# A change to a kernel

A Trainium2 kernel in raw Bass. Each change is traced through the code before it is run; then its result is given, and at the end why.

## The inputs

From the reference program:

~~~python
kernel_name = 'mk_seq_postln_d2_jaxref_r8_da7a6e'
~~~

The reference program's inputs, by name, type and shape:

~~~text
L0_attn_x: float32 [2, 2048, 128]
L0_attn_ln_g: float32 [128]
L0_attn_ln_b: float32 [128]
L0_attn_f_in_w: float32 [512, 128]
L0_attn_f_conv_w: float32 [256, 4]
L0_attn_f_conv_b: float32 [256]
L0_attn_f_xproj_w: float32 [96, 256]
L0_attn_f_dt_w: float32 [256, 64]
L0_attn_f_dt_b: float32 [256]
L0_attn_f_Alog: float32 [256, 16]
L0_attn_f_D: float32 [256]
L0_attn_f_out_w: float32 [128, 256]
L0_attn_b_in_w: float32 [512, 128]
L0_attn_b_conv_w: float32 [256, 4]
L0_attn_b_conv_b: float32 [256]
L0_attn_b_xproj_w: float32 [96, 256]
L0_attn_b_dt_w: float32 [256, 64]
L0_attn_b_dt_b: float32 [256]
L0_attn_b_Alog: float32 [256, 16]
L0_attn_b_D: float32 [256]
L0_attn_b_out_w: float32 [128, 256]
L0_ffn_router_w: float32 [128, 8]
L0_ffn_up_w: float32 [7, 128, 512]
L0_ffn_gate_w: float32 [7, 128, 512]
L0_ffn_down_w: float32 [7, 512, 128]
L0_ffn_shared_up_w: float32 [128, 512]
L0_ffn_shared_gate_w: float32 [128, 512]
L0_ffn_shared_down_w: float32 [512, 128]
L1_attn_w_qkv: float32 [128, 512]
L1_attn_b_qkv: float32 [512]
L1_attn_w_g: float32 [128, 256]
L1_attn_b_g: float32 [256]
L1_attn_w_p: float32 [256, 128]
L1_attn_b_p: float32 [128]
L1_ffn_Wr: float32 [8, 128]
L1_ffn_br: float32 [8]
L1_ffn_W1: float32 [8, 512, 128]
L1_ffn_b1: float32 [8, 512]
L1_ffn_W2: float32 [8, 128, 512]
L1_ffn_b2: float32 [8, 128]
~~~

## The kernel

This version passes the check below. Parts that the changes do not touch are left out, as marked.

~~~python
import concourse.bass as bass
from concourse import mybir
from contextlib import ExitStack
import numpy as np
F32, BF16, U32, I32 = mybir.dt.float32, mybir.dt.bfloat16, mybir.dt.uint32, mybir.dt.int32
ALU, ACT, AX = mybir.AluOpType, mybir.ActivationFunctionType, mybir.AxisListType
ds = bass.ds
P = 128
B, T, D = 2, 2048, 128
NT = B * T // P
TB = T // P
DI, NS, RK, TAPS = 256, 16, 64, 4
HALO = TAPS - 1
CH = 512
NCH = B * T // CH
HF = DI // P
FF, NE = 512, 8
FK = FF // P
ST = NT + NE - 1
GC = TB // 2
GT = NT // 2
SG = GT + NE - 1
NH, DK, DV = 8, 16, 32
EV = NH * DV
EPS = 1e-5
UNITS = 2 * NCH
# ... lines 27 to 33 stand in the diff
HQ = P // 2
SLOTS, DAS, BG = 4, 4, 2
HHS, HCS = 6, 4
LAG = 4
SPREAD = 0.7285826634011618
FACTORS = ((0.9233720474324719, 0.5983295270873473), (-0.5618955766453696, 1.062684925042419))
LN2 = 0.6931471805599453
W_U = 0
W_Z = W_U + TAPS * DI
W_X = W_Z + DI
W_DT = W_X + HF * P
W_O = W_DT + DI
W_CB = W_O + HF * D
W_DB = W_CB + HF
W_D = W_DB + HF
W_A = W_D + HF
W_N = W_A + HF * NS
RC_REV = 0
RC_RUN = RC_REV + NE
RC_MULT = RC_RUN + NE * NT
RC_ONE = RC_MULT + NT
RC_J = RC_ONE + NE
RC_RUN1 = RC_J + 2 * SG
RC_N = RC_RUN1 + NE * GT
def flat(t):
    return t.rearrange("p a c -> p (a c)")
def view(t, n, w, off=0):
    return t[:, off:off + n * w].rearrange("p (n w) -> p n w", n=n)
def by_batch(t):
    return t.rearrange("p (b c) d -> p b c d", b=B)
def build(nc, a, out):
    pe, v, act, g, sy = nc.tensor, nc.vector, nc.scalar, nc.gpsimd, nc.sync
    with ExitStack() as ctx:
        def sem(name):
            return ctx.enter_context(nc.semaphore(name))
        used = {}
        def unused(name):
            used[name] = used.get(name, 0) + 1
            return name if used[name] == 1 else f"{name}_{used[name]}"
        def sb(scope, name, shape, dt=F32):
            return scope.enter_context(nc.sbuf_tensor(unused(name), shape, dt))
        def bank(scope, name, n=1):
            return scope.enter_context(nc.psum_tensor(unused(name), [P, n * 512], F32))
        s_phase = sem("phase_done")
        phases = [0]
        def phase_end(done=(pe, v, act, g, sy)):
            phases[0] += len(done)
            for e in done:
                e.drain().then_inc(s_phase, 1)
            for e in (pe, v, act, g, sy):
                e.wait_ge(s_phase, phases[0])
        bx = sb(ctx, "residual", [P, NT, D])
        ident = sb(ctx, "ident", [P, P])
        number = sb(ctx, "number", [P, NT])
        eps = sb(ctx, "eps", [P, 1])
        rw0 = sb(ctx, "rw0", [P, 32])
        stats = sb(ctx, "stats", [P, NT, 6])
        moments = sb(ctx, "moments", [P, NT, 2])
        rstd = sb(ctx, "rstd", [P, NT])
        shift = sb(ctx, "shift", [P, NT])
        xsorted = [nc.dram_tensor(f"xsorted{layer}", (n * P, D + 1), F32, kind="Internal").ap() for layer, n in enumerate((ST, 2 * SG))]
        PADS = [(rows, first, min(first + 6 * P, n * P)) for rows, n in zip(xsorted, (ST, 2 * SG)) for first in range(0, n * P, 6 * P)]
        bcrows = nc.dram_tensor("bcrows", (UNITS, 2 * NS, CH), F32, kind="Internal").ap()
        ytoken = nc.dram_tensor("ytoken", ((NT + 2 * SG) * P, D), F32, kind="Internal").ap()
        s_x = [sem(f"x_in{k}") for k in range(4)]
        s_const, s_eps = sem("const_in"), sem("eps_and_halo_set")
        s_stats, s_mom, s_root = sem("tile_stats"), sem("moments_made"), sem("roots_made")
        s_rstd, s_shift = sem("rstd_made"), sem("shift_made")
        s_nv, s_ns, s_ng = sem("normed_by_vector"), sem("normed_by_scalar"), sem("normed_by_gpsimd")
        count = {"stats": 0, "mom": 0, "root": 0, "rstd": 0, "shift": 0, "nv": 0, "ns": 0, "ng": 0}
        def vector_stats(tiles):
            for t in tiles:
                v.bn_stats(stats[:, t, :], bx[:, t, :]).then_inc(s_stats, 1)
            count["stats"] += len(tiles)
        def vector_moments(tiles):
            v.wait_ge(s_stats, count["stats"])
            for t in tiles:
                i = v.bn_aggr(moments[:, t, :], stats[:, t, :])
            i.then_inc(s_mom, 1)
            count["mom"] += 1
# ... lines 114 to 153 left out
        def layer0_mamba():
# ... lines 155 to 173 left out
            with ExitStack() as k:
# ... lines 175 to 216 left out
                def pair_of(s):
                    return s // NS * len(PAIRS) + BY_P.index(s % NS) // 2
                def handed():
                    order = [("square", 0, f, h) for f in range(2) for h in range(HF)] + [("relu", 0, h) for h in range(HF)]
                    for s in range(STEPS):
                        m, n = s // NS, s % NS
                        if n in BY_P:
                            order += [("flow", pair_of(s), BY_P.index(n) % 2, j) for j in range(2)]
# ... lines 225 to 258 left out
                def made(by, s):
                    return s // NS * len(by) + (by.index(s % NS) if s % NS in by else len(by)) + 1
# ... lines 261 to 263 left out
                def scanned(s):
                    k = s % NS
                    return (turn["flow", pair_of(s), HF - 1, BY_P.index(k) % 2] if k in BY_P else turn["step", s, HF - 1]) + 1
                def by_vector(s):
                    return s % NS in BY_V
                def by_pe(s):
                    return s % NS in BY_P
# ... lines 271 to 277 left out
                def mamba_tensor():
# ... lines 279 to 350 left out
                    def spread_b(s):
                        m, n = s // NS, s % NS
                        if made(BY_V, s) >= 2:
                            pe.wait_ge(s_db, made(BY_V, s) - 1)
                        pe.wait_ge(s_turnk, min(turned_count(m, 2) + (1 if n - 2 > BT_AT else 0), turned_count(UNITS - 1, 2)))
                        pe.matmul(pb[:, :], sel[:, n:n + 1].broadcast_to([P, P]), crow[m % 2][:, :], start=True, stop=True).then_inc(s_b, 1)
                    def turn_b(m):
                        pe.wait_ge(s_crow, m + 1)
                        if m >= 1:
                            pe.wait_ge(s_db, before(BY_V, NS * (m - 1) + BT_AT + 2))
# ... lines 361 to 364 left out
                    def turn_dtu(m, h):
                        pe.wait_ge(s_dtu, m + 1)
                        if m >= 1:
                            pe.wait_ge(s_db, len(BY_V) * m)
# ... lines 369 to 372 left out
                    def inflow(s):
                        m, k, h = s // NS, pair_of(s), BY_P.index(s % NS) % 2
# ... lines 375 to 385 left out
                    def add_up(s):
# ... lines 387 to 393 left out
                        if n in DD_AT:
                            h, m = DD_AT.index(n), s // NS
# ... lines 396 to 439 left out
                    for s in range(STEPS):
# ... lines 441 to 443 left out
                        if s + 2 < STEPS and by_vector(s + 2):
                            spread_b(s + 2)
                        if s + 1 < STEPS and by_pe(s + 1) and n not in (10, 11):
# ... lines 447 to 464 left out
                    for s in range(STEPS - LAG, STEPS):
# ... lines 466 to 469 left out
                def mamba_scalar():
# ... lines 471 to 483 left out
                    def keep_rows(m):
                        act.wait_ge(s_xp, m + 1)
                        if m >= 2:
                            act.wait_ge(s_cout, 16 * (m - 1))
                            act.wait_ge(s_b, len(BY_V) * (m - 1))
# ... lines 489 to 558 left out
                    def decays(s):
# ... lines 560 to 564 left out
                        if by_pe(s):
                            k, h = pair_of(s), BY_P.index(n) % 2
                            for j in range(2):
                                q = 4 * k + 2 * h + j
                                if q >= DAS:
                                    k0, j0 = (q - DAS) // 4, (q - DAS) % 4
                                    act.wait_ge(s_taken, turn["flow", k0, j0 // 2, j0 % 2] + 1)
                                a = W_A + h * NS + PAIRS[k % len(PAIRS)][j]
                                act.activation(da[q % DAS][:, :], dt[m % 2][:, h, :], ACT.Exp, scale=wd[m % 2][:, a:a + 1]).then_inc(s_slot, 1)
                        else:
                            for h in range(HF):
                                i = turn["step", s, h]
                                act.wait_ge(s_taken, free(i))
                                act.activation(pa[i % SLOTS][:, :], dt[m % 2][:, h, :], ACT.Exp,
                                               scale=wd[m % 2][:, W_A + h * NS + n:W_A + h * NS + n + 1]).then_inc(s_slot, 1)
                    def keep_b(m):
                        act.wait_ge(s_turned, turned_count(m, 0))
                        if m >= 2:
                            act.wait_ge(s_dg, len(PAIRS) * (m - 1))
                        act.activation(bt[m % 2][:, :, :], view(pb, 4, P)[:, :, 0:NS], ACT.Identity).then_inc(s_turnk, 1)
                    def keep_dtu(m, h):
                        act.wait_ge(s_turned, turned_count(m, 1 + h))
                        act.activation(dtut[:, :, h * P:(h + 1) * P], view(pb, 4, P), ACT.Identity).then_inc(s_turnk, 1)
                    def keep_sum(m):
                        act.wait_ge(s_ysum, NS * (m + 1))
                        if m >= 1:
                            act.wait_ge(s_yback, HF * m)
                        act.activation(yt[:, :], py[:, :], ACT.Identity).then_inc(s_yt, 1)
                    def keep_state(s):
                        if not followed(s // NS):
                            return
                        act.wait_ge(s_taken, scanned(s))
                        act.activation(st[:, s // NS % 2, s % NS, :], hh[s % HHS][:, :, CH - 1], ACT.Identity).then_inc(s_st, 1)
                    def roots(tiles, made):
                        act.wait_ge(s_mom, made)
                        t = slice(tiles.start, tiles.stop)
                        act.activation(rstd[:, t], moments[:, t, 1], ACT.Sqrt, bias=eps[:, 0:1]).then_inc(s_root, 1)
                        count["root"] += 1
                    def keep_turned(e):
                        act.wait_ge(s_xturn, e + 1)
                        act.activation(turned_to(e), turn_bank(e), ACT.Identity, bias=lnp[:, 1:2], scale=lnp[:, 0:1]).then_inc(s_xt, 1)
                    def decay_rates(i):
                        act.wait_ge(s_w[i], 48)
                        act.activation(wd[i][:, W_A:W_N], wd[i][:, W_A:W_N], ACT.Exp).then_inc(s_wset, 1)
                    def d_times_u(m):
                        if m + 1 < UNITS:
                            act.wait_ge(s_slot, slot_count(turn["relu", m + 1, HF - 1]))
                        for h in range(HF):
                            i = act.activation(rx[:, h, :], uz[m % 2][:, h, :], ACT.Identity, scale=wd[m % 2][:, W_D + h:W_D + h + 1])
                        i.then_inc(s_wset, 1)
                    def first_silu(h):
                        act.wait_ge(s_pre, h + 1)
                        i = act.activation(uz[0][:, h, :], pre[:, h, :], ACT.Silu)
                        if h == HF - 1:
                            i.then_inc(s_uz, 1)
                    act.wait_ge(s_eps, 1)
                    act.activation(ab[:, 0, 0:1], eps[:, 0:1], ACT.Sqrt)
                    roots(range(0, 4), 1)
                    act.wait_ge(s_small, 96)
                    keep_turned(0)
                    decay_rates(0)
                    act.wait_ge(s_const, 16)
                    act.activation(ident2[:, :], ident[:, :], ACT.Identity, scale=2.0).then_inc(s_wset, 1)
                    roots(range(4, TB), 2)
                    keep_pre(0, 0)
                    first_silu(0)
                    keep_pre(0, 1)
                    first_silu(1)
                    roots(range(TB, NT), 3)
                    act.activation(ab[:, 0, 0:1], eps[:, 0:1], ACT.Sigmoid)
                    keep_rows(0)
                    first_abs(0)
                    first_abs(1)
                    sigmoid(0)
                    z_squared(0)
                    square(0, 0)
                    act.wait_ge(s_pre, 4)
                    square(0, 1)
                    relu_again(0)
                    keep_pre(1, 0)
                    keep_b(0)
                    decays(0)
# ... lines 647 to 653 stand in the diff
                            keep_b(s // NS + 1)
                        if s % NS < HF:
                            keep_dtu(s // NS, s % NS)
                        if s % NS == PAIRS[0][0] - 1:
                            decays(s + 2)
                        if s >= 2:
                            keep_state(s - 2)
                        if s == 1:
                            keep_pre(1, 1)
                        if s in (0, 2):
                            keep_turned(3 + s)
                            keep_turned(4 + s)
                        if s == 3:
                            keep_turned(7)
# ... lines 668 to 674 stand in the diff
                            if n == 1:
                                act.wait_ge(s_mom, mom0 + 6)
                                roots_to(0, pq)
                            if n == 6:
                                act.activation(xn[:, :, D], number[:, :], ACT.Identity).then_inc(s_ns, 1)
                                count["ns"] += 1
                                act.wait_ge(s_shift, shift0 + 1)
                            if 6 <= n < 12:
                                first = 4 * ORDER[n - 6]
                                scalar_normed(xn, range(first, first + 4))
                    keep_state(STEPS - 2)
                    keep_state(STEPS - 1)
                    act.wait_ge(s_mom, mom0 + 7)
                    roots_to(1, pq)
                    act.wait_ge(s_shift, shift0 + 2)
                    scalar_normed(xn, range(NT - 4, NT))
                    keep_sum(UNITS - 1)
                    collect(UNITS - 1)
                def mamba_vector():
                    def factor(m, f):
                        for h in range(HF):
                            i = turn["square", m, f, h]
                            v.wait_ge(s_slot, slot_count(i))
                            if f > 0:
                                v.wait_ge(s_taken, turn["square", m, f - 1, h] + 1)
                            v.scalar_tensor_tensor(dt[m % 2][:, h, :], pa[i % SLOTS][:, :], FACTORS[f][1],
                                                   ab[:, h, :] if f == 0 else dt[m % 2][:, h, :], ALU.add, ALU.mult).then_inc(s_taken, 1)
                    def finish(m):
                        for h in range(HF):
                            i = turn["relu", m, h]
                            v.wait_ge(s_slot, slot_count(i))
                            v.wait_ge(s_taken, turn["square", m, 1, h] + 1)
                            v.tensor_tensor(dt[m % 2][:, h, :], pa[i % SLOTS][:, :], dt[m % 2][:, h, :], ALU.add).then_inc(s_taken, 1)
                    def prep(m, n):
                        if m < UNITS:
                            if n in (10, 11):
                                factor(m, n - 10)
                            if n == 12:
                                finish(m)
                    def inflow(s):
                        m = s // NS
                        if s % NS == BY_V[0]:
                            v.wait_ge(s_dtu, m + 1)
                        v.wait_ge(s_b, made(BY_V, s))
                        if s >= HHS:
                            v.wait_ge(s_hc, s - HHS + 1)
                            v.wait_ge(s_st, kept_states(s - HHS))
                        v.tensor_tensor(hh[s % HHS][:, :, :], dtu[m % 2][:, :, :],
                                        pb[:, :].unsqueeze(1).broadcast_to([P, HF, CH]), ALU.mult).then_inc(s_db, 1)
                    def scan(s):
                        m, n = s // NS, s % NS
                        first = m // 2 % (NCH // B) == 0
                        if n == 0 and not first:
                            v.wait_ge(s_st, kept_states(NS * (m - 1) - 1))
                        if by_pe(s):
                            k, h = pair_of(s), BY_P.index(n) % 2
                            own = PAIRS[k % len(PAIRS)]
                            if h == 0 and NS * m + own[1] >= HHS:
                                v.wait_ge(s_hc, NS * m + own[1] - HHS + 1)
                                v.wait_ge(s_st, kept_states(NS * m + own[1] - HHS))
                            v.wait_ge(s_pin, 2 * k + h + 1)
                            for j, nj in enumerate(own):
                                i, q = turn["flow", k, h, j], 4 * k + 2 * h + j
                                v.wait_ge(s_slot, slot_count(i))
                                inflows = pa2[i // 2 % (SLOTS // 2)][:, j::2]
                                v.tensor_tensor_scan(hh[(NS * m + nj) % HHS][:, h, :], da[q % DAS][:, :], inflows,
                                                     0.0 if first else st[:, m % 2, nj, h:h + 1], ALU.mult, ALU.add).then_inc(s_taken, 1)
                        else:
                            if by_vector(s):
                                v.wait_ge(s_db, made(BY_V, s))
                            else:
                                v.wait_ge(s_gdb, made(BY_G, s))
                            for h in range(HF):
                                i = turn["step", s, h]
                                v.wait_ge(s_slot, slot_count(i))
                                v.tensor_tensor_scan(hh[s % HHS][:, h, :], pa[i % SLOTS][:, :], hh[s % HHS][:, h, :],
                                                     0.0 if first else st[:, m % 2, n, h:h + 1], ALU.mult, ALU.add).then_inc(s_taken, 1)
                    def gate(m):
                        if m >= 1:
                            v.wait_ge(s_op, m)
# ... lines 755 to 810 left out
                    rows(1)
                    rows(2)
                    v.wait_ge(s_small, 96)
                    keep_turned(1)
                    negated(0)
                    rows(3)
                    reciprocals(range(TB, NT), 3)
                    rows(4)
                    first_z(0)
                    taps(1)
                    first_z(1)
                    keep_turned(2)
                    factor(0, 0)
                    factor(0, 1)
                    finish(0)
                    first_dt_times_u()
                    for s in range(STEPS):
                        m, n = s // NS, s % NS
                        if s + 1 < STEPS and by_vector(s + 1):
                            inflow(s + 1)
                        scan(s)
                        if s == 6:
                            negated(1)
                        if n == 13 and m >= 1:
                            chunk_stats(m - 1)
                        if n == 14 and m >= 1 and is_second(m - 1):
                            t = tiles_of_chunk(m - 1)
                            vector_moments(range(t.start, t.stop))
                        if n == LAG + 1 and m >= 1:
                            gate(m - 1)
                        prep(m + 1, n)
                        if m == UNITS - 1:
                            if n == LAG:
                                shifts(0, pq)
                    shifts(1, pq)
                    gate(UNITS - 1)
                def mamba_gpsimd():
                    def dt_times_u(m):
                        g.wait_ge(s_taken, dt_count(m))
                        g.wait_ge(s_uz, m + 1)
                        if m >= 2:
                            g.wait_ge(s_db, len(BY_V) * (m - 1))
                            g.wait_ge(s_gdb, len(BY_G) * (m - 1))
                            g.wait_ge(s_turned, turned_count(m - 2, 2))
                        g.tensor_tensor(dtu[m % 2][:, :, :], dt[m % 2][:, :, :], uz[m % 2][:, 0:HF, :], ALU.mult).then_inc(s_dtu, 1)
                    def inflow(s):
                        m, i = s // NS, BY_G.index(s % NS)
                        if i == 0:
                            g.wait_ge(s_dtu, m + 1)
                        if i % BG == 0:
                            g.wait_ge(s_bin[i // BG], 16 * len(BY_G[i:i + BG]) * (m + 1))
                        if s >= HHS:
                            g.wait_ge(s_hc, s - HHS + 1)
                            g.wait_ge(s_st, kept_states(s - HHS))
                        g.tensor_tensor(hh[s % HHS][:, :, :], dtu[m % 2][:, :, :],
                                        bs[i // BG][:, i % BG, :].unsqueeze(1).broadcast_to([P, HF, CH]), ALU.mult).then_inc(s_gdb, 1)
                    def b_diagonals(k):
                        m, own = k // len(PAIRS), PAIRS[k % len(PAIRS)]
                        if k % len(PAIRS) == 0:
                            g.wait_ge(s_turnk, turned_count(m, 0))
                        if k >= DGS:
                            g.wait_ge(s_pin, 2 * (k - DGS) + 2)
                        columns = bt[m % 2][:, :, own[0]:own[1] + 1].rearrange("p t n -> p n t")
                        g.tensor_tensor(dg[k % DGS][:, :, :, :], eye2[:, :].unsqueeze(1).unsqueeze(1).broadcast_to([P, 2, 4, HQ]),
                                        columns.unsqueeze(3).broadcast_to([P, 2, 4, HQ]), ALU.mult).then_inc(s_dg, 1)
                    def times_c(s):
                        g.wait_ge(s_taken, scanned(s))
                        j = s // CG
                        if s % CG == 0:
                            g.wait_ge(s_cin[j % 2], 16 * (j // 2 + 1))
                        if s >= HCS:
                            g.wait_ge(s_ysum, s - HCS + 1)
                        g.tensor_tensor(hc[s % HCS][:, :, :], hh[s % HHS][:, :, :], cs[j % 2][:, s % CG, :].unsqueeze(1).broadcast_to([P, HF, CH]),
                                        ALU.mult).then_inc(s_hc, 1)
                    g.wait_ge(s_rstd, 3)
                    for e in (5, 6, 7):
                        for kt, t in enumerate(tiles_of_turn(e)):
                            g.tensor_scalar(turn_rows(e)[:, kt, :], bx[:, t, :], moments[:, t, 0:1], rstd[:, t:t + 1],
                                            ALU.subtract, ALU.mult).then_inc(s_ng, 1)
                        count["ng"] += 4
                    g.wait_ge(s_small, 96)
                    inflow(0)
                    b_diagonals(0)
                    inflow(1)
                    for s in range(STEPS):
                        m, n = s // NS, s % NS
                        if s + 3 < STEPS and (s + 3) % NS in BY_G and s + 3 > 1:
                            inflow(s + 3)
                        for k in range(1, UNITS * len(PAIRS)):
                            if s == NS * (k // len(PAIRS)) + PAIRS[k % len(PAIRS)][0] - 7:
                                b_diagonals(k)
                        times_c(s)
                        if n == 12 and m + 1 < UNITS:
                            dt_times_u(m + 1)
                def mamba_sync():
                    for q, t in enumerate((slice(0, 4), slice(4, TB), slice(TB, TB + 8), slice(TB + 8, NT))):
                        sy.dma_start(bx[:, t, :], a["x"][:, t, :]).then_inc(s_x[q], 16)
                        if q == 0:
                            sy.dma_start(ident[:, :], a["ident"]).then_inc(s_const, 16)
                        if q < 2:
                            weights, in_u = conv[q]
                            sy.dma_start(weights[:, :, :], a["conv_w"][:, q, :]).then_inc(s_w[q], 16)
                            sy.dma_start(in_u, a["in_u"][:, q, :]).then_inc(s_w[q], 16)
                            sy.dma_start(wd[q][:, W_Z:W_N], a["mamba_w"][:, q, :]).then_inc(s_w[q], 16)
                        if q == 0:
                            sy.dma_start(lnp[:, :], a["lnp"]).then_inc(s_small, 16)
                            sy.dma_start(keep[:, :], a["keep"]).then_inc(s_small, 16)
                            sy.dma_start(sel[:, :], a["sel"]).then_inc(s_small, 16)
                            sy.dma_start(number[:, :], a["number"]).then_inc(s_small, 16)
                            sy.dma_start(rw0[:, :], a["rw0"]).then_inc(s_small, 16)
                            sy.dma_start(eye2[:, :], a["eye2"]).then_inc(s_small, 16)
                    def rows_out(m):
                        sy.wait_ge(s_crow, m + 1)
                        sy.dma_start(bcrows[m], crow[m % 2][0:2 * NS, :]).then_inc(s_cout, 16)
                    def c_in(j):
                        m, r = j // (NS // CG), j % (NS // CG)
                        if r == 0:
                            sy.wait_ge(s_cout, 16 * (m + 1))
                        if j >= 2:
                            sy.wait_ge(s_hc, CG * (j - 1))
                        sy.dma_start(cs[j % 2][:, :, :], bcrows[m][NS + r * CG:NS + (r + 1) * CG, :].partition_broadcast(P)).then_inc(s_cin[j % 2], 16)
                    def b_in(m, r, part=slice(0, BG)):
                        own = BY_G[r * BG:(r + 1) * BG]
                        if r == 0:
                            sy.wait_ge(s_cout, 16 * (m + 1))
                        if m >= 1:
                            sy.wait_ge(s_gdb, made(BY_G, (m - 1) * NS + own[-1]))
                        for i, n in list(enumerate(own))[part]:
                            sy.dma_start(bs[r][:, i, :], bcrows[m][n, :].partition_broadcast(P)).then_inc(s_bin[r], 16)
                    rows_out(0)
                    b_in(0, 0)
                    c_in(0)
                    for m in range(UNITS):
                        if m >= 1:
                            rows, first, end = PADS[m - 1]
                            sy.dma_start(rows[first:end, :], a["pads"][first:end, :]).then_inc(s_pads, 16)
                        c_in(4 * m + 1)
                        c_in(4 * m + 2)
                        if m + 1 < UNITS:
                            rows_out(m + 1)
                            b_in(m + 1, 0)
                        c_in(4 * m + 3)
                        if m + 1 < UNITS:
                            c_in(4 * m + 4)
                mamba_tensor()
                mamba_sync()
                mamba_scalar()
                mamba_vector()
                mamba_gpsimd()
                phase_end()
        s_rt, s_re = sem("router_in"), sem("experts_in")
        s_shared = sem("shared_w_in")
        s_xsort, s_scat, s_ret = sem("sorted_in"), sem("scattered"), sem("returned")
        s_back = [sem(f"back_in{i}") for i in range(4)]
        s_back0 = sem("first_back_in")
        s_gturn, s_gxt = sem("x4_turned"), sem("x4_kept")
        s_glog, s_lt, s_lg = sem("logits_made_and_turned"), sem("turned_logits_kept"), sem("logits_kept")
        s_route, s_exps, s_hot, s_rank = sem("route_step"), sem("exps_made"), sem("hot_made"), sem("ranks_made")
        s_pos, s_expert, s_token = sem("positions_made"), sem("experts_known"), sem("tokens_known")
        s_sug, s_ssg, s_sht, s_sdn, s_sadd = (sem("shared_up_gate"), sem("shared_silu"), sem("shared_hidden"),
                                              sem("shared_down"), sem("shared_added"))
        s_tx, s_txt, s_ug, s_sg = sem("xs_turned"), sem("xs_kept"), sem("up_gate"), sem("silu_made")
        s_wup, s_wgate = sem("up_weights_kept"), sem("gate_weights_kept")
        s_ht, s_yo, s_ys = sem("hidden_made"), sem("y_made"), sem("y_kept")
        s_zero = sem("pad_zeroed")
        routed = {"route": 0}
# ... lines 977 to 987 left out
                before = sb(k, "before", [P, P], BF16)
# ... lines 989 to 1412 left out
        def layer1(rot, held, s_tab, s_rot, s_centre, xn, ysort0, factor2):
# ... lines 1414 to 1437 left out
            with ExitStack() as k:
# ... lines 1439 to 1473 left out
                before, every = sb(k, "before", [P, P], BF16), sb(k, "every", [P, P], BF16)
# ... lines 1475 to 1501 left out
                def ahead(c):
# ... lines 1503 to 1505 left out
                def spreads(c):
                    return sum((1 <= t <= TB) + (ahead(t) is not None) + (behind(t) is not None) for t in range(c + 1))
# ... lines 1508 to 1653 left out
                def turn_xs(j):
                    if j in HALVES:
                        h = HALVES.index(j)
# ... lines 1657 to 2053 left out
                def retention_vector():
# ... lines 2055 to 2097 left out
                    def inverse(c):
                        if c >= 1:
                            v.wait_ge(s_lr, c)
                        for chunk, s_made, at in ((ahead(c), s_imo, 0), (behind(c), s_omo, B)):
# ... lines 2102 to 2114 left out
                    def in_shift(c):
# ... lines 2116 to 2118 left out
                        v.scalar_tensor_tensor(ish[c % 2][:, :], means[:, :, ahead(c)], -1.0, lr[:, c, 0:B], ALU.mult, ALU.mult).then_inc(s_ish, 1)
# ... lines 2120 to 2459 left out
~~~

## The check

Each version is built for the chip and then run in the instruction-level simulator with its race detector on. The run must end, and the outputs must be finite and agree with the reference within bounds. A version can fail by a data race, a semaphore race, a deadlock, NaN or inf, wrong values, a read of memory that it has not written, or a refusal by the build. The simulator fills memory that was never written with NaN and refuses most reads of bytes that still belong to an earlier tile.

## Change 1, to the kernel above

~~~diff
--- before.py
+++ after.py
@@ -27,7 +27,7 @@
 STEPS = UNITS * NS
 CG = 4
 BY_G = (0, 1)
-BY_V = (4, 5, 6, 9, 10, 13)
+BY_V = (6, 9, 10, 13, 14, 15)
 BY_P = tuple(n for n in range(NS) if n not in BY_G + BY_V)
 PAIRS = tuple(BY_P[i:i + 2] for i in range(0, len(BY_P), 2))
 DGS = 3
@@ -647,7 +647,7 @@
                     for s in range(STEPS):
                         if s % NS == LAG and s >= NS:
                             keep_sum(s // NS - 1)
-                        ahead = s + 1 < STEPS and by_pe(s + 1) and BY_P.index((s + 1) % NS) % 2 and (s + 1) % NS < 10
+                        ahead = s + 1 < STEPS and by_pe(s + 1) and BY_P.index((s + 1) % NS) % 2 and (s + 1) % NS in (3, 8)
                         if s + 1 < STEPS and not ahead:
                             decays(s + 1)
                         if s % NS == BT_AT + 1 and s // NS + 1 < UNITS:
@@ -668,7 +668,7 @@
                         if s == 4:
                             decay_rates(1)
                         prep(s // NS + 1, s % NS)
-                        if s % NS == PAIRS[1][0] - 1:
+                        if s % NS == PAIRS[2][0] - 1:
                             decays(s + 2)
                         if s // NS == UNITS - 1:
                             n = s % NS
~~~

### Trace

1. The hunks, in order.
   - Hunk 1: `BY_V` becomes (6, 9, 10, 13, 14, 15). It feeds the derived `BY_P` and `PAIRS`, and so `pb`, `dg`, `da`, `pa`, `hh`, `s_db`, `s_dg`, `s_pin`, `s_slot` and `s_taken`.
   - Hunk 2: `ahead` in `mamba_scalar` selects n in (3, 8) instead of odd pair members below 10.
   - Hunk 3: the early `decays(s + 2)` is keyed on `PAIRS[2][0] - 1` instead of `PAIRS[1][0] - 1`.

2. Derived tables. Old `BY_P` = 2, 3, 7, 8, 11, 12, 14, 15, with pairs (2,3), (7,8), (11,12), (14,15). New `BY_P` = 2, 3, 4, 5, 7, 8, 11, 12, with pairs (2,3), (4,5), (7,8), (11,12). Both have 8 entries and 4 pairs, and `BY_V` still has 6, so `len(BY_V) * m` and `len(PAIRS) * (m - 1)` keep their values. Every pair is consecutive, so `own[0]:own[1] + 1` in `b_diagonals` still gives two columns.

3. Is every decay on the scalar engine issued exactly once? The odd members are 3, 5, 8 and 12. Steps 3 and 8 are skipped at s = 2 and 7. They are issued at s = 1 (`PAIRS[0][0] - 1`) and s = 6 (`PAIRS[2][0] - 1` = 7 - 1). Steps 5 and 12 fail the test `in (3, 8)`, so `decays(s + 1)` issues them. Order is 2, 3, 4, 5, 6, 7, 8 and so on, once each. Hunks 2 and 3 agree with each other.

4. Do slot pairs stay aligned for `pa2[i // 2 % (SLOTS // 2)]`? A flow takes two turns, a step takes HF = 2, and squares and relu come in twos, so a flow's first turn is even. The `da` index `q = 4*k + 2*h + j` runs 0..3 for each pair, and its wait names the flow four uses back through `turn`. This stays consistent.

5. Does `pb` survive vector steps 14 and 15? `spread_b(14)` issues at n = 12 and `spread_b(15)` at n = 13, each waiting `s_db` for `made(BY_V, s) - 1`. `turn_dtu(m, h)` waits `s_db` for `len(BY_V) * m`, which includes step 15 of the previous unit. The vector engine does `inflow(15)` at its n = 14, needing `s_hc` only for step 9, so no cycle shows there. The next unit's first spread, step 6, comes at n = 4, after the n = 0 and 1 `keep_dtu` calls. The value of `BT_AT` and the `turn_b` call that uses it are left out.

6. Who writes `dg` for each pair? Only `b_diagonals(k)`, on GPSIMD. `b_diagonals(0)` is called before the loop. The others are called when `s == NS * (k // len(PAIRS)) + PAIRS[k % len(PAIRS)][0] - 7`, for k from 1 and s from 0. Old k = 1: 0 + 7 - 7 = 0, matched at s = 0. New k = 1: 0 + 4 - 7 = -3. No s in `range(STEPS)` equals -3. New k = 2 gives 7 - 7 = 0 and k = 3 gives 4. In unit 1, k = 4 gives 16 + 2 - 7 = 11 and k = 5 gives 13. So exactly one call, `b_diagonals(1)`, is lost.

7. Does anything else fill `dg[1 % DGS]`, that is `dg[1]`, before pair 1 uses it? k = 2 writes `dg[2]` and k = 3 writes `dg[0]`. k = 4 writes `dg[1]`, but only at s = 11 and behind `s_pin >= 2 * (4 - 3) + 2` = 4, which needs pair 1's own two inflows. So pair 1, steps 4 and 5 of unit 0, has no diagonal written for it. This is the first mamba block, and no printed line fills `dg` earlier.

8. Does the tensor engine stop instead of reading? The wait in its `inflow` is left out. `s_dg` rises by one per call, and `keep_b` counts it as `len(PAIRS) * (m - 1)`, so a wait of k + 1 = 2 is the natural form for pair 1. The increments are k = 0 (value 1) and k = 2 at s = 0 (value 2). The count of 2 is therefore met by the wrong call, and the matmul for step 4 would read the unwritten `dg[1]`. That memory holds NaN.

9. Further consequences. Only 31 of 32 increments occur, so a wait of 32 for the last pair, k = 31, would hang at the end of the run. That comes much later than step 4 of unit 0.

10. Weighing. Hunks 2 and 3 close. Hunk 1 drops `b_diagonals(1)` on every schedule. The first forecast event is the read of never-written `dg[1]`. NaN would follow in `pa`, then `hh`, and a late hang is the alternative if the read passes unnoticed. The forecast is a failure by reading unwritten memory.

Verdict before the run: it reads memory that it has not written, or goes out of bounds (chance of passing: 3 in 100).

### Result

The version read memory that it had not written, or went out of bounds.

~~~text
RuntimeError: Attempt to read data for sbuf tensor dg1 (id: 57) accessed memory that's uninitialized
~~~

## Trying a fix

Step 6 found it: with `PAIRS[1][0]` now 4, k = 1 matches s = -3, so `b_diagonals(1)` never runs. The message's `dg1` is likely the buffer `dg[1]` of step 7. The new `BY_V` triggers this. The repair must make that call once, before k = 2, so that the `s_dg` counts keep their order.

~~~diff
--- before.py
+++ after.py
@@ -898,5 +898,5 @@
                             inflow(s + 3)
                         for k in range(1, UNITS * len(PAIRS)):
-                            if s == NS * (k // len(PAIRS)) + PAIRS[k % len(PAIRS)][0] - 7:
+                            if s == max(0, NS * (k // len(PAIRS)) + PAIRS[k % len(PAIRS)][0] - 7):
                                 b_diagonals(k)
                         times_c(s)
~~~

At s = 0 the loop now calls k = 1 and then k = 2. Both are below `DGS` = 3, so neither waits on `s_pin`, and `dg[1]` and `dg[2]` are filled in count order. Every other k keeps its step, giving 32 increments. No memory is added. The remaining risk lies in left-out lines: `BT_AT`, the slot order and the sharing of `pb` by spreads 14 and 15. The printed waits show no cycle, so a pass is likelier than not. Chance of passing: 84 in 100.

The patched version passed the check.

The pass confirms that the restored call fills the buffer in time and that the remaining trigger steps hold in the simulator; the patched version was not run on a chip. The patch cures the fault and gives up no part of the change. The forecast's "32 increments" is false: `UNITS` is 16, so 64 pairs give 64 increments. That `dg1` is `dg[1]` was inferred over a left-out allocation. No run tested hunks 2 and 3 alone.

## Why change 1 failed

The rule comes from the message and the code: bytes that a matmul multiplies, as here, must be written before they are read. Before the change the trigger itself protected pair 1, since 7 - 7 gave s = 0, the first turn of the loop. The call now made at s = 0 follows `b_diagonals(0)`, which has waited for unit 0's turned B.

A chip would be harmed: the code shows that pair 1's diagonals are never built, so its steps would use leftover bytes (not run).

The trace in hindsight. The forecast was right, and by the real cause. Step 6 decided it, and step 7 rightly ruled out every other early writer. Step 9 is false: "Only 31 of 32 increments occur" and "the last pair, k = 31". `NCH` is 4096 / 512 = 8 and `UNITS` is 16, so there are 16 * 4 = 64 pairs, 63 increments in the failing version and a last k of 63. Its late hang was not run, and the patched version makes the 64th call. Step 8 guessed the left-out wait on `s_dg`; the message settles that the read took place, but not that wait's form. Steps 4 and 5 leaned partly on left-out lines, and the patched version's pass raises no objection to them. One phrase in step 4 is loose: `q` runs from 4k to 4k + 3, and it is `q % DAS` that runs 0..3 for each pair.

To carry over. When a change moves entries in a schedule tuple, evaluate each equality trigger derived from it for the first items, and check that an item whose trigger falls before the loop's start is still issued, once and in order.
